# A change to a kernel

A Trainium2 kernel in raw Bass. Each change is traced through the code before it is run; then its result is given, and at the end why.

## The inputs

From the reference program:

~~~python
kernel_name = 'mk_flamingo_gated_d1_seqx_r2_9f6bb4'
~~~

The reference program's inputs, by name, type and shape:

~~~text
x: float32 [2, 2048, 512]
ctx_1024: float32 [2, 154, 512]
g_xattn: float32 [1]
g_ffn: float32 [1]
L0_xattn_wq: float32 [512, 1024]
L0_xattn_wk: float32 [512, 1024]
L0_xattn_wv: float32 [512, 1024]
L0_xattn_wo: float32 [1024, 512]
L0_xattn_bo: float32 [512]
L0_xattn_w1: float32 [512, 2048]
L0_xattn_b1: float32 [2048]
L0_xattn_w2: float32 [2048, 512]
L0_xattn_b2: float32 [512]
L0_xattn_ln1_g: float32 [512]
L0_xattn_ln1_b: float32 [512]
L0_xattn_ln2_g: float32 [512]
L0_xattn_ln2_b: float32 [512]
L0_ffn_Wg: float32 [8, 512]
L0_ffn_W1: float32 [8, 512, 2048]
L0_ffn_b1: float32 [8, 2048]
L0_ffn_W2: float32 [8, 2048, 512]
L0_ffn_b2: float32 [8, 512]
~~~

## The kernel

This version passes the check below. Parts that the changes do not touch are left out, as marked.

~~~python
from contextlib import ExitStack
import concourse.bass as bass
from concourse import mybir
F32 = mybir.dt.float32
F16 = mybir.dt.float16
I32 = mybir.dt.int32
U32 = mybir.dt.uint32
ALU = mybir.AluOpType
ACT = mybir.ActivationFunctionType
AX = mybir.AxisListType.X
P = 128
RSQRT_MAGIC = 1597463007.0
# ... lines 13 to 41 left out
PHASES = DENSE + len(ITEMS)
GROUPS = 8
STEPS = 8
AUX = {"A", "B", "C", "D", "E", "F", "G", "L", "pt", "k", "tt", "cp", "M"}
AUX_ACT = {"A", "B", "C", "D", "E", "G"}
START = (0, 6, 11, 16)
ROUTE = (11, 17, 22, 28)
FRONT = ("m0 m1 D0 E0 A1 N2 W0 W1 W2 W3 B1 W4 W5 W6 W7 C1 r0 r1 F0 D1 E1 A2 N3 u0 f0 Q2 B2 C2 F1 G0 D2 E2 A3 m2 f1 Q3 B3 C3 F2 G1 "
         "D3 E3 m3 f2 w0 W8 W9 F3 G2 w1 f3 W10 W11 W12 W13 W14 W15 G3 n0 w2 w3 w4 w5 a0 r2 r3")
def prologue_schedule():
    out = [("P", i) for i in range(4)] + [("t", i) for i in range(3)] + [("P", i) for i in range(4, 8)]
    out += [("c", 0), ("K", 0)] + [("P", i) for i in range(8, 12)]
    out += [("K", 1), ("V", 0), ("X", 0), ("V", 1), ("K", 2), ("V", 2)]
    out += [("A", 0, 0), ("N", 0, 1), ("Q", 0, 1), ("B", 0, 0), ("C", 0, 0)]
    for e in FRONT.split():
        if e[0] in "mWw":
            out.append((e[0], int(e[1:])))
        elif e[0] in "rua":
            out.append((e[0], 1, int(e[1:])))
        elif e[0] == "n":
            out += [("N", 1, int(e[1:])), ("Q", 1, int(e[1:]))]
        else:
            out.append((e[0], 0, int(e[1:])))
    return out
def turn_tiles(i):
    return [2 * (i % 2), 2 * (i % 2) + 1] if i < HALVES else [0, 1, 2, 3]
def conversions():
    order, at, use = [], {}, {}
    def group(e, m, home, used, g, up, down=None):
        order.append((e, m, home))
        for half, slot in enumerate((up, up if down is None else down)):
            at.setdefault((g + slot // SLOTS, slot % SLOTS), []).append((len(order) - 1, half))
        for i in used:
            use[DENSE + i, m] = len(order) - 1
    g = DENSE - 1
    for n, (e, m) in enumerate(((1, 0), (1, 1), (0, 0), (0, 1), (0, 2), (1, 2), (0, 3), (1, 3), (0, 4), (0, 5), (0, 6))):
        group(e, m, ("r", m) if e else ("w", m), (1,) if e else (0, 4), g, (1, 3, 5, 8, 12, 14, 17, 19, 21, 25, 29)[n])
    g = DENSE
    group(0, 7, ("w", 7), (0, 4), g, 10, 13)
    group(1, 4, ("x", 0), (1,), g, 15, 17)
    group(1, 5, ("z", 0), (1,), g, 20, 21)
    group(1, 6, ("q", 0), (1,), g, 32, 33)
    g = DENSE + 1
    group(1, 7, ("r", 0), (1,), g, 4, 8)
    group(2, 0, ("r", 1), (2,), g, 10, 14)
    group(2, 1, ("r", 2), (2,), g, 18, 20)
    group(2, 2, ("r", 3), (2,), g, 24, 28)
    group(2, 3, ("z", 0), (2, 3), g, 36)
    g = DENSE + 2
    group(2, 4, ("r", 0), (2, 3), g, 6, 8)
    group(2, 5, ("r", 1), (2, 3), g, 12)
    group(2, 6, ("r", 2), (2, 3), g, 18)
    group(2, 7, ("r", 3), (2, 3), g, 21, 22)
    g = DENSE + 3
    for n in range(3):
        group(2, n, ("r", n), (3,), g, (5, 10, 14)[n], (8, 12, 16)[n])
    for m, home in enumerate((("r", 3), ("z", 0), ("r", 0), ("r", 1), ("r", 2), ("w", 0), ("w", 1), ("w", 2))):
        group(1, m, home, (5,), g, (18, 22, 26, 33, 37, 41, 45, 49)[m], (20, 24, 28, 35, 39, 43, 47, 51)[m])
    homes = [("w", m) for m in range(GROUPS)] + [("r", k) for k in range(MW_RING)]
    for n in range(GROUPS * (len(ITEMS) - HALVES)):
        i, m = HALVES + n // GROUPS, n % GROUPS
        group(ITEMS[i][0], m, homes[(n + 3) % len(homes)], (i,), DENSE + i - 1, 24 + 4 * m)
    return order, at, use
def group_order(g):
    return [4, 5, 6, 7, 3, 0, 1, 2] if g == DENSE + 3 else list(range(GROUPS))
def phase_events(g):
    at = [[] for _ in range(SLOTS)]
    def put(p, *events):
        at[p] += events
    def lists(e, b, p):
        for n in range(4):
            put(p + n, ("O", e, b, n))
        put(p + 6, ("M", e, b))
    if g == DENSE - 1:
        put(3, ("th", 0))
        put(6, ("tt", 0))
        put(8, ("cp", 0))
    if 1 <= g < DENSE:
        for j in range(4):
            put(j, ("Y", g - 1, j))
# ... lines 122 to 127 stand in the diff
    if 1 <= g < DENSE:
        put(5, ("y", g - 1))
    if g == HALF_DENSE + 1:
        put(1, ("s1", 0), ("ex", 0), ("s2", 0), ("px", 0))
        for n in range(4):
            put((5, 10, 16, 22)[n], ("pt", 0, n))
    for k, (h, c, d) in enumerate(((5, 24, 27), (5, 28, 31), (6, 1, 5), (6, 6, 11), (6, 12, 16), (6, 17, 22), (6, 23, 26), (6, 27, 30))):
        if g == h:
            put(c, ("kc", 0, k))
            put(d, ("k", 0, k))
    if g + 1 < DENSE:
        for j in range(4):
            b = START[j]
            for off, name in ((2, "B"), (2, "C"), ((4, 3, 3, 4)[j], "d"), ((8, 7, 7, 8)[j], "F"), ((11, 10, 10, 11)[j], "g")):
                if j == 0 and off == 4:
                    put(START[1] - 3, ("N", g + 1, 1), ("Q", g + 1, 1))
                put(b + off, (name, g + 1, j))
                if j in (1, 2) and off == 3:
                    put(b + off, ("N", g + 1, j + 1), ("Q", g + 1, j + 1))
            if j == 0 and g:
                put(1, ("Q", g + 1, 0))
    if g + 1 < DENSE:
        put(11, ("a", g + 1, 2))
        put(16, ("a", g + 1, 3))
    if g + 2 < DENSE:
        for j in range(4):
            put((11, 16, 21, 27)[j], ("r", g + 2, j))
        put(20, ("u", g + 2, 0))
        put(26, ("N", g + 2, 0))
        put(29, ("a", g + 2, 0))
    if g < DENSE - 1:
        put(7, ("u", g + 1, 1))
    if g == DENSE - 1:
        lists(0, 0, 9)
        lists(1, 0, 14)
        lists(2, 0, 20)
        put(15, ("gather", 0))
        put(20, ("gather", 1))
        for n, p in enumerate((23, 24, 27, 28)):
            put(p, ("T", n // 2, n))
    if g == DENSE:
        for j in range(4):
            put(j, ("Y", 7, j))
        put(4, ("y", 7))
        for j in range(4):
# ... lines 173 to 178 stand in the diff
            put(23 + n, ("pt", 1, n))
    for k in range(STEPS):
        for s, name in (((26, 34, 39, 44, 49, 54, 59, 66)[k], "kc"), ((30, 38, 43, 48, 53, 58, 63, 70)[k], "k")):
            if g == DENSE + s // SLOTS:
                put(s % SLOTS, (name, 1, k))
    i = g - DENSE
    if i == 1:
        put(0, ("gather", 2))
        put(22, ("T", 2, 0))
        put(24, ("T", 2, 1))
    if i == 2:
        put(7, ("th", 1))
        put(8, ("tt", 1))
        put(11, ("cp", 1))
        lists(2, 1, 14)
        put(20, ("gather", 3))
        put(27, ("T", 3, 2))
        put(28, ("T", 3, 3))
        lists(0, 1, 24)
    if i == 3:
        lists(1, 1, 0)
        put(0, ("gather", 4))
        put(6, ("gather", 5))
        put(12, ("T", 4, 0))
        put(14, ("T", 4, 1))
    if i == 4:
        lists(3, 0, 0)
        lists(3, 1, 8)
        put(15, ("gather", 6))
        put(18, ("T", 5, 2))
        put(20, ("T", 5, 3))
    if i == 5:
        for q in range(4):
            put(10 + 4 * q, ("T", 6, q))
        lists(4, 0, 0)
        lists(4, 1, 8)
    if i >= HALVES:
        if i + 1 < len(ITEMS):
            put(0, ("gather", i + 1))
            for q in range(4):
                put(13 + 3 * q, ("T", i + 1, q))
        if i + 2 < len(ITEMS):
            for b in range(2):
                lists(ITEMS[i + 2][0], b, 15 + 9 * b)
    if i >= 0:
        put(26, ("pre", i))
    for p in range(SLOTS):
        put(p, *[("v", *n) for n in CONV_AT.get((g, p), [])])
    return at
CONV, CONV_AT, CONV_USE = conversions()
def build(nc, t):
    x_d, ctx_d = t["x"], t["ctx_1024"]
    B, S, D = x_d.shape
    CTX = ctx_d.shape[1]
    INNER = t["L0_xattn_wq"].shape[1]
    MLP = t["L0_xattn_w1"].shape[1]
    E = t["L0_ffn_Wg"].shape[0]
    K = D // P
    CT = INNER // P
    FT = MLP // P
    HD = 64
    NT = B * S // P
    TB = S // P
    CHUNKS = NT // 4
    HALF = CHUNKS // 2
    TOPK = 256
    REST = CTX - P
    assert (D, INNER, MLP, E, B, CHUNKS, 4 * FT * 2) == (512, 1024, 2048, 8, 2, DENSE, 128)
    x_rows = x_d.rearrange("b s d -> (b s) d")
    out_rows = t["out"].rearrange("b s d -> (b s) d")
    z_rows = [nc.dram_tensor(f"z_scratch{b}", (S, 2 * D), F16, kind="Internal").ap() for b in range(B)]
    wp_rows = nc.dram_tensor("wp_scratch", (P, 8192), F16, kind="Internal").ap()
    W1_d, W2_d = t["L0_ffn_W1"], t["L0_ffn_W2"]
    PRO = prologue_schedule()
    PLAN = [phase_events(g) for g in range(PHASES)]
    def walk():
        for g in range(PHASES):
            for p in range(SLOTS):
                yield from PLAN[g][p]
    AUX_ORDER = [e for e in PRO if e[0] in AUX] + [e for e in walk() if e[0] in AUX]
    U = {e: n for n, e in enumerate(AUX_ORDER)}
    A = {e: n for n, e in enumerate(e for e in AUX_ORDER if e[0] in AUX_ACT)}
    PRO_BANK = {"A": ("ph", 0), "G": ("ph", 0), "F": ("ph", 1), "B": ("pa", 0), "C": ("pa", 1), "D": ("py", 2), "E": ("py", 3)}
    LISTS = [e for e in walk() if e[0] == "M"]
    LIST_AT = {e[1:]: n for n, e in enumerate(LISTS)}
    for c in range(CHUNKS):
        for j in range(4):
            assert U["C", c, j] == U["B", c, j] + 1
# ... lines 267 to 299 left out
    with ExitStack() as ctx:
# ... lines 301 to 344 left out
        def two(c, j):
            return j % 2 if c == CHUNKS - 1 else 0
        def z_slot(c, j):
            return (z[:, 0, :], sq[:, :])[two(c, j)]
        def z_parts(c, j):
            if c == CHUNKS - 1 and j > 1:
                return QREG[:, (j - 2) * D:(j - 1) * D].bitcast(F16)
            return (z[:, 1, :], xn[:, :])[two(c, j)].bitcast(F16)
        def zT_slot(c, j):
            turned = zT[:, :, :].rearrange("p k n -> p (k n)").bitcast(F16).rearrange("p (h k n) -> p h k n", h=2, k=K)
            return (turned, xT[:, :, :, :])[two(c, j)]
# ... lines 356 to 362 left out
        rows = sb("rows", [P, 6, D])
# ... lines 364 to 392 left out
        enough = sb("enough", [P, 2], F16)
        count = sb("count", [P, 1])
# ... lines 395 to 416 left out
        py = ctx.enter_context(nc.psum_tensor("py", [P, 4, 512], F32))
        ph = ctx.enter_context(nc.psum_tensor("ph", [P, 2, 512], F32))
        pa = ctx.enter_context(nc.psum_tensor("pa", [P, 2, 512], F32))
        def bank_for(e):
# ... lines 421 to 423 left out
            return pa[:, U[e] % 2, :]
# ... lines 425 to 456 left out
        pe_aux = sem("pe_aux")
# ... lines 458 to 463 left out
        z_hi, z_lo = sem("z_high"), sem("z_split")
        s_zT = [sem(f"z_turned{j}") for j in range(2)]
# ... lines 466 to 476 left out
        s_zst = [sem(f"z_stored{j}") for j in range(2)]
# ... lines 478 to 556 left out
        for name, *i in PRO:
            es = {"c": [("c", n) for n in range(3)], "K": [("K", i[0], h) for h in range(2)],
                  "V": [("V", i[0], h) for h in range(2)]}.get(name, [(name, *i)])
            for e in es:
                if e in KV or e in U:
                    at = ("py", kv_at(e)) if e in KV else PRO_BANK[name]
                    BEFORE[e] = user.get(at)
                    user[at] = e
        KV_ACT = {e: n for n, e in enumerate(e for e in kv_list() if e[0] in ("t", "K", "W"))}
        def row0(c, j):
            return c * (4 * P) + j * P
        def b1m_of(e, f):
            return b1m[:, e * FT + f:e * FT + f + 1]
        def f_of(g, s):
            return 2 * group_order(g)[s // 2] + s % 2
        block = ctx.enter_context(nc.Block())
        @block.sync
        def _(sp):
            def load_piece(i):
                if i >= RAW_RING:
                    sp.wait_ge(raw_lo, i - RAW_RING + 1)
                sp.dma_start(raw_view(i), pieces[i][0]).then_inc(s_raw[i % RAW_RING], 16)
            def load_x(c, j):
                if c:
                    sp.wait_ge(x_used, 4 * c + j - 3)
                sp.dma_start(xin[:, j, :], x_rows[row0(c, j):row0(c, j) + P, :]).then_inc(s_x[j], 16)
            def load_dense(i):
                at = dense_at(i)
                if at >= DENSE_RING:
                    sp.wait_ge(pe_kv, KV["W", CT + at - DENSE_RING] + 1)
                elif i >= DENSE_RING:
                    sp.wait_ge(dn_lo, max(k for k in range(i) if dense_at(k) == at) + 1)
                else:
                    sp.wait_ge(kv_done, KV["t", i] + 1 if i < 3 else KV["c", 2] + 1)
                sp.dma_start(dense_view(i), dense[i][0]).then_inc(s_dn[at], 16)
            def load_group(n):
                e, m, _ = CONV[n]
                if n == 0:
                    sp.wait_ge(tk_cnt, STEPS)
                elif n == 1:
                    for s in (s_xT, s_qT, s_nT):
                        sp.wait_ge(s, 16 * 4 * (CHUNKS - 1))
                else:
                    sp.wait_ge(mw_lo, 2 * n - 2)
                w1s = W1_d[e, :, m * 2 * P:(m + 1) * 2 * P].rearrange("(k p) n -> p k n", p=P)
                w2s = W2_d[e, m * 2 * P:(m + 1) * 2 * P, :].rearrange("(f p) n -> p f n", p=P)
                sp.dma_start(raw_up(n), w1s).then_inc(s_mw[0][n % 2], 16)
                sp.dma_start(raw_down(n), w2s).then_inc(s_mw[1][n % 2], 16)
            for b in range(B):
                sp.dma_start(ctx_t[b], ctx_d[b, 0:P, :]).then_inc(s_ctx, 16)
            sp.wait_ge(s_ctxz, 1)
            for b in range(B):
                sp.dma_start(ctx_t[2][32 * b:32 * b + REST, :], ctx_d[b, P:CTX, :]).then_inc(s_ctx, 16)
            rest = []
            for i, w in enumerate((t["L0_xattn_ln1_g"], t["L0_xattn_ln1_b"], t["L0_xattn_ln2_g"],
                                   t["L0_xattn_ln2_b"], t["L0_xattn_bo"], t["L0_xattn_b2"])):
                rest.append((rows[:, i, :], w.partition_broadcast(P)))
            for i, w in enumerate((t["g_xattn"], t["g_ffn"])):
                rest.append((gate[:, i:i + 1], w.partition_broadcast(P)))
            rest.append((b1raw[:, 0, :], t["L0_ffn_b1"].rearrange("e (f p) -> (e f) p", p=P)))
            rest.append((b1raw[0:FT, 1, :], t["L0_xattn_b1"].rearrange("(f p) -> f p", p=P)))
            rest.append((wgraw, t["L0_ffn_Wg"]))
            for dst, src in rest[:2]:
                sp.dma_start(dst, src).then_inc(s_ln1, 16)
            for name, *i in PRO:
                if name == "P":
                    load_piece(i[0])
                if (name, i[0]) == ("P", 3):
                    for dst, src in rest[2:]:
                        sp.dma_start(dst, src).then_inc(s_const, 16)
                if (name, i[0]) == ("P", 7):
                    for j in range(4):
                        load_x(0, j)
            sp.wait_ge(raw_lo, Q_PIECES)
            sp.dma_start(wo_raw, t["L0_xattn_wo"].rearrange("(c p) n -> p c n", p=P)).then_inc(s_wo, 16)
            for i in range(DENSE_RING):
                load_dense(i)
            sp.wait_ge(pe_kv, KV["V", 2, 1] + 1)
            sp.dma_start(xs, x_rows[4 * P:8 * P, :].rearrange("(j p) n -> p j n", p=P)).then_inc(s_xs, 16)
            for j in range(4):
                load_x(1, j)
                if j == 2:
                    load_dense(DENSE_RING)
            def store_xa(c):
# ... lines 641 to 650 stand in the diff
                elif c == CHUNKS - 1 and j > 1:
                    sp.wait_ge(pe_aux, U["L", c, j - 2] + 1)
                elif c or j:
                    n = 4 * c + j - 1
                    sp.wait_ge(pe_aux, U["L", n // 4, n % 4] + 1)
                sp.wait_ge(z_lo, 4 * c + j + 1)
                sp.dma_start_transpose(out=zT_slot(c, j).rearrange("p h k n -> p (h k) n"),
                                       in_=z_parts(c, j)).then_inc(s_zT[j % 2], 16)
            def load_b2(i):
                if i >= 2:
                    sp.wait_ge(pre_done, PRE[i - 1])
                else:
                    sp.wait_ge(xh_ready, 4 * CHUNKS)
                e = ITEMS[i][0]
                sp.dma_start(mb2[i % 2], t["L0_ffn_b2"][e:e + 1, :].broadcast_to([P, D])).then_inc(s_mb2[i % 2], 16)
            def turn_x(c, j):
                n, before = 4 * (c - 1) + j, 4 * c + j - 1
                sp.wait_ge(x_lo, n + 1)
                sp.wait_ge(pe_aux, U["C", before // 4, before % 4] + 1)
                sp.dma_start_transpose(out=xT[:, :, :, :].rearrange("p h k n -> p (h k) n"), in_=x_parts).then_inc(s_xT, 16)
            def turn_q(c, j):
                n, before = 4 * (c - 1) + j, 4 * c + j - 1
                sp.wait_ge(q_lo, n + 1)
                sp.wait_ge(pe_aux, U["F", before // 4, before % 4] + 1)
                sp.dma_start_transpose(out=qT[:, :, :, :].rearrange("p h c n -> p (h c) n"), in_=q_parts).then_inc(s_qT, 16)
            def both_parts(buf):
                return ARENA[:, buf * 4096 + 2048:buf * 4096 + 4096].bitcast(F16).rearrange("p (k n) -> p k n", k=2 * K)
            def turn_xn(c, j):
                sp.wait_ge(n_lo, 4 * (c - 1) + j + 1)
                if c == 1 and j == 0:
                    sp.wait_ge(dn_lo, max(i for i in range(FILL, FILL + CT) if dense_at(i) >= DENSE_RING + 4) + 1)
                if c >= 2:
                    sp.wait_ge(h_ready, FT * (c - 1))
                sp.dma_start_transpose(out=both_parts(c % 2)[:, :, j * P:(j + 1) * P], in_=n_parts).then_inc(s_nT, 16)
            def turn_tokens(i, q):
                buf, at = x_half(DENSE + i)
                at += P * turn_tiles(i).index(q)
                sp.wait_ge(s_g[q], GATHERED[i, q])
                readers = [g for g in range(DENSE + i) if x_half(g)[0] == buf and 0 <= at - x_half(g)[1] < tokens(g)]
                sp.wait_ge(h_ready, FT * (readers[-1] + 1))
                if i == 2:
                    sp.wait_ge(s2_done, GROUP_END[AT_HOME["x"][0]])
                sp.dma_start_transpose(out=both_parts(buf)[:, :, at:at + P], in_=zg[:, q, :]).then_inc(s_tT[q], 16)
            first, ends = slice(4096, 5120), (slice(0, 4096), slice(5120, 8192))
            sp.wait_ge(kv_done, KV["W", CT + 1] + 1)
            sp.dma_start(wp_rows[:, first], WP1[:, first]).then_inc(s_wst[0], 16)
            for i in (DENSE_RING + 1, FILL, FILL + 1, DENSE_RING + 2, DENSE_RING + 3):
                load_dense(i)
            turn_x(1, 0)
            sp.wait_ge(kv_done, KV["W", B * CT - 1] + 1)
            for part in ends:
                sp.dma_start(wp_rows[:, part], WP1[:, part]).then_inc(s_wst[1], 16)
            for i in range(FILL + 2, FILL + CT):
                load_dense(i)
            for g in range(PHASES):
                if 1 <= g <= DENSE:
                    store_xa(g - 1)
                if g >= DENSE:
                    load_b2(g - DENSE)
                for p in range(SLOTS):
                    if g == 0 and p == 3:
                        for i in range(FILL + CT, FILL + CT + DENSE_RING):
                            load_dense(i)
                    if g == 0 and FILL + CT + DENSE_RING <= p + 9 < len(dense):
# ... lines 715 to 726 stand in the diff
                            turn_q(*i)
                        if name == "g":
                            turn_xn(*i)
                        if name == "T":
                            turn_tokens(*i)
                        if name == "F" and i[0] + 1 < CHUNKS:
                            load_x(i[0] + 1, i[1])
                        if name == "v" and i[1] == 1 and i[0] + 2 < len(CONV):
                            load_group(i[0] + 2)
                if g == HALF - 2:
                    sp.wait_ge(s_wst[0], 16)
                    sp.wait_ge(s_wst[1], 32)
                    sp.wait_ge(pe_aux, U["F", HALF - 1, 3] + 1)
                    sp.dma_start(WQP[:, 8192:16384], wp_rows).then_inc(s_wld, 16)
                if g == DENSE - 2:
                    load_group(0)
                    load_group(1)
            for q in range(4):
                sp.wait_ge(s_sc[q], 16 * SCATTERED[len(ITEMS)][q])
        @block.gpsimd
        def _(pool):
            ch = Chain(pool, s_poolc)
            pool.memset(ctx_t[2], 0.0).then_inc(s_ctxz, 1)
            ch(pool.memset(ident[:, :], 0.0))
            ch(pool.memset(ones16[:, :], 1.0))
            ch(pool.iota(tile_id[:, :], pattern=[[P, TB]], base=0, channel_multiplier=1,
                         allow_small_or_imprecise_dtypes=True))
            ch(pool.memset(below16[:, :], 1.0))
            pool.iota(iota16[:, :], pattern=[[1, TOPK]], base=0, channel_multiplier=0,
                      allow_small_or_imprecise_dtypes=True).then_inc(s_pool0, 1)
            ch.wait()
            pool.affine_select(out=ident[:, :], in_=ident[:, :], compare_op=ALU.not_equal, fill=1.0,
                               base=0, pattern=[[-1, P]], channel_multiplier=1).then_inc(s_pool0, 1)
            pool.affine_select(out=below16[:, :], in_=below16[:, :], compare_op=ALU.is_gt, fill=0.0,
                               base=0, pattern=[[1, P]], channel_multiplier=-1).then_inc(s_pool0, 1)
            pool.iota(bits[:, 3:4], pattern=[[0, 1]], base=0, channel_multiplier=1,
                      allow_small_or_imprecise_dtypes=True).then_inc(s_pool0, 1)
            pool.iota(xh[:, 0:P].bitcast(I32), pattern=[[1, P]], base=P, channel_multiplier=-1,
                      allow_small_or_imprecise_dtypes=True).then_inc(s_pool0, 1)
            for i in (2, 3):
                pool.memset(vctx[i], 0.0).then_inc(s_pool0, 1)
            pool.wait_ge(s_crow, 1)
            for i in range(3):
                pool.wait_ge(ctx_norm, i + 1)
                ch(pool.tensor_tensor(ctx_t[i], ctx_t[i], g1r, ALU.mult))
                ch.wait()
                pool.tensor_tensor(ctx_t[i], ctx_t[i], b1r, ALU.add).then_inc(ctx_aff, 1)
            def norm_affine(c, j):
                pool.wait_ge(normed, 4 * c + j + 1)
                ch(pool.tensor_tensor(xh, xh, g1r, ALU.mult))
                ch.wait()
                pool.tensor_tensor(xh, xh, b1r, ALU.add).then_inc(xh_ready, 1)
            def add_bo(c, j):
                pool.wait_ge(q_made, 4 * c + j + 1)
                pool.tensor_tensor(qb[:, j % 2, :], qb[:, j % 2, :], bor, ALU.add).then_inc(qb_ready, 1)
            def x1_affine(c, j):
                a = acc[c % 2][:, j, :]
                pool.wait_ge(x_used, 4 * c + j + 1)
                pool.tensor_tensor(a, a, tb2r, ALU.add).then_inc(acc_ready, 1)
                pool.wait_ge(xn_norm, 4 * c + j + 1)
                ch(pool.tensor_tensor(xn[:, :], xn[:, :], g2r, ALU.mult))
                ch.wait()
                pool.tensor_tensor(xn[:, :], xn[:, :], b2r, ALU.add).then_inc(xn_ready, 1)
            def widen(b):
                pool.wait_ge(tk_prob, b + 1)
                if b:
                    pool.wait_ge(xn_ready, 4 * CHUNKS)
                else:
                    pool.wait_ge(s_wst[0], 16)
                    pool.wait_ge(s_wst[1], 32)
                for n in range(4):
                    pool.tensor_copy(rep[b][:, 512 * n:512 * n + 512].rearrange("p (t c e) -> p t c e", t=4, c=P // E),
                                     prob_of(b)[:, 4 * n:4 * n + 4, :].unsqueeze(2).broadcast_to([P, 4, P // E, E])
                                     ).then_inc(tk_wide, 1)
            def gather(i):
                e, of = ITEMS[i]
                pool.wait_ge(tk_ids, max(LIST_AT[e, b] for b in of) + 1)
                for s in range(2):
                    pool.wait_ge(s_zst[s], 32 * (HALF if of == (0,) else CHUNKS))
                for n, q in enumerate(turn_tiles(i)):
                    if i < 2:
                        pool.wait_ge(x_used, 4 * CHUNKS)
# ... lines 809 to 812 left out
                    pool.indirect_dma_start(
                        out=zg[:, q, :], out_offset=None, in_=z_rows[at // 2][:, :],
                        in_offset=bass.IndirectOffsetOnAxis(ap=ids[:, e, at:at + 1], axis=0),
                        bounds_check=S - 1, oob_is_err=False).then_inc(s_g[q], 16)
            def scatter(i):
                e, of = ITEMS[i]
                if i == 0:
                    for j in range(4):
                        for k in range(2):
                            pool.wait_ge(s_out[k][j], 16 * HALF)
# ... lines 823 to 827 left out
                    pool.wait_ge(y_evac, EVAC[DENSE + i, y_banks(DENSE + i)[n]])
                    pool.indirect_dma_start(
                        out=out_rows[:, :], out_offset=bass.IndirectOffsetOnAxis(ap=rows_out[:, e, at:at + 1], axis=0),
                        in_=y, in_offset=None, bounds_check=B * S - 1, oob_is_err=True,
                        compute_op=ALU.add).then_inc(s_sc[q], 16)
            def gated_bias(i):
                a, h = staging(i)
                pool.wait_ge(s_mb2[i % 2], 16 * (i // 2 + 1))
                if i < 4 and h == 0:
                    for k in range(4):
                        pool.wait_ge(s_out[a][k], 16 * HALF)
                elif i >= 4:
                    for k in range(4):
                        pool.wait_ge(s_sc[k], 16 * SCATTERED[i - 1][k])
                e, of = ITEMS[i]
                pool.wait_ge(tk_ids, max(LIST_AT[e, b] for b in of) + 1)
                for n, y in enumerate(out_tiles(i)):
                    at = 2 * of[0] + n
                    pool.tensor_tensor(y, mb2[i % 2], gsb[:, e, at:at + 1].broadcast_to([P, D]), ALU.mult).then_inc(pre_done, 1)
            def event(name, *i):
                if name == "N":
                    norm_affine(*i)
                elif name == "pre":
                    gated_bias(*i)
                elif name == "Q":
                    add_bo(*i)
                elif name == ("F" if i[0] else "f"):
                    x1_affine(*i)
                elif name == "gather":
                    gather(*i)
                elif name == "px":
                    widen(*i)
            pool.wait_ge(s_crow, 2)
            norm_affine(0, 0)
            add_bo(0, 0)
            pool.wait_ge(pe_kv, KV["V", 2, 1] + 1)
            pool.memset(mT[:, :, :, :].rearrange("p b c n -> p (b c n)"), 0.0).then_inc(s_mz, 1)
            for e in PRO:
                if e[0] in ("N", "Q", "f") and e not in (("N", 0, 0), ("Q", 0, 0)):
                    event(*e)
            for g in range(PHASES):
                for p in range(SLOTS):
                    for e in PLAN[g][p]:
                        event(*e)
                if g >= DENSE:
                    scatter(g - DENSE)
                ch.reset()
        @block.scalar
        def _(act):
            def piece_hi(i):
                act.wait_ge(s_raw[i % RAW_RING], 16 * (i // RAW_RING + 1))
                dst = pieces[i][1][0]
                act.activation(dst, raw_view(i), ACT.Copy, scale=WS).then_inc(raw_hi, 1)
            def dense_hi(i):
                act.wait_ge(s_dn[dense_at(i)], dense_turn(i))
                act.activation(dense[i][1][0], dense_view(i), ACT.Copy, scale=WS).then_inc(dn_hi, 1)
            def kv_piece(name, i):
                if name == "t":
                    act.wait_ge(pe_kv, KV[name, i] + 1)
                    act.activation(knT[:, 0, :, i * P:(i + 1) * P],
                                   py[:, kv_at((name, i)), :].rearrange("p (k n) -> p k n", k=K),
                                   ACT.Copy).then_inc(act_kv, 1)
                elif name == "K":
                    for h in range(2):
                        act.wait_ge(pe_kv, KV[name, i, h] + 1)
                        if i or h:
                            act.wait_ge(kv_sq, 2 * i + h)
                        act.activation(xn[:, :], py[:, KV[name, i, h] % 4, :], ACT.Square).then_inc(act_kv, 1)
                elif name == "W":
                    act.wait_ge(pe_kv, KV[name, i] + 1)
                    act.activation(wp[i // CT][0][:, i % CT, :], py[:, kv_at((name, i)), :], ACT.Copy,
                                   scale=WS).then_inc(act_kv, 1)
            def aux_hi(e, dst, scale=1.0):
                src = bank_for(e)
                act.wait_ge(pe_aux, U[e] + 1)
                if len(dst.shape) == 3:
                    src = src.rearrange("p (k n) -> p k n", k=dst.shape[1])
                act.activation(dst, src, ACT.Copy, scale=scale).then_inc(act_aux, 1)
            def square(e, n):
                act.wait_ge(pe_aux, U[e] + 1)
# ... lines 908 to 916 stand in the diff
                elif name in ("D", "E"):
                    h = int(name == "E")
                    aux_hi(e, qT[:, 0, 4 * h:4 * h + 4, :])
                elif name == "G":
                    aux_hi(e, xnT[i[0] % 2][0][:, :, i[1] * P:(i[1] + 1) * P])
                elif name == "a":
                    n = 4 * i[0] + i[1] - 4
                    act.wait_ge(xh_ready, n + 5)
                    act.wait_ge(s_xT if n else s_wst[0], 16 * max(n, 1))
                    act.activation(x_parts[:, 0:D], xh, ACT.Copy).then_inc(x_hi, 1)
                elif name == "d":
                    n = 4 * i[0] + i[1] - 4
                    act.wait_ge(aux_done, U["C", *i] + 1)
                    act.wait_ge(s_qT if n else s_wst[1], 16 * (n or 2))
                    act.activation(q_parts[:, 0:INNER], QREG[:, 0:INNER], ACT.Copy).then_inc(q_hi, 1)
                elif name == "g":
                    n = 4 * i[0] + i[1] - 4
                    act.wait_ge(xn_ready, n + 5)
                    act.wait_ge(s_nT if n else s_wst[1], 16 * (n or 2))
                    act.activation(n_parts[:, 0:D], xn[:, :], ACT.Copy).then_inc(n_hi, 1)
                elif name == ("Z" if i[0] < CHUNKS - 1 else "h"):
                    c, j = i
                    act.wait_ge(z_ready, 4 * c + j + 1)
                    if c == CHUNKS - 1 and j == 1:
                        act.wait_ge(n_lo, 4 * (CHUNKS - 1))
                    elif c == CHUNKS - 1 and j > 1:
                        act.wait_ge(pe_aux, U["M", 2, 0] + 1)
                    elif c or j:
                        n = 4 * c + j - 1
                        act.wait_ge(s_zst[n % 2], z_turn(n // 4, n % 4))
                        act.wait_ge(s_zT[n % 2], z_turn(n // 4, n % 4))
                    act.activation(z_parts(c, j)[:, 0:D], z_slot(c, j), ACT.Copy).then_inc(z_hi, 1)
                elif name == "ex":
                    act.wait_ge(tk_sub, i[0] + 1)
                    act.activation(prob_of(i[0]), prob_of(i[0]), ACT.Exp, scale=QK_BACK).then_inc(tk_exp, 1)
                elif name == "v":
                    group_hi(*i)
            def gelu(g, s):
                n, N = g * FT + s, tokens(g)
                act.wait_ge(h_ready, n + 1)
                if n >= 2:
                    act.wait_ge(h_split, n - 1)
                if g < DENSE:
                    act.activation(gf[:, s % 2, :], ph[:, s % 2, :], ACT.Gelu, bias=b1d[:, s:s + 1],
                                   scale=QK_BACK).then_inc(gelu_done, 1)
                else:
                    bias = b1m_of(ITEMS[g - DENSE][0], f_of(g, s))
                    act.activation(gf[:, s % 2, 0:N], ph[:, s % 2, 0:N], ACT.Gelu_apprx_tanh, bias=bias,
                                   scale=QK_BACK).then_inc(gelu_done, 1)
                act.wait_ge(gelu_done, n + 1)
                if n >= 2:
                    act.wait_ge(s2_done, n - 1)
                act.activation(hT[:, s % 2, 0, 0:N], gf[:, s % 2, 0:N], ACT.Copy, scale=HS).then_inc(h_high, 1)
            def group_hi(n, half):
                (at, k), held = CONV[n][2], IN_HOME[n]
                if held is not None:
                    act.wait_ge(s2_done, GROUP_END[held])
                elif at == "w":
                    act.wait_ge(s2_done if half else h_ready, (CHUNKS - 1) * FT + 2 * k + 2)
                elif at == "r" and k >= 2:
                    act.wait_ge(pe_aux, U["F", CHUNKS - 1, 3] + 1)
                elif at == "x":
                    act.wait_ge(h_ready, CHUNKS * FT)
                elif at in ("z", "q"):
                    for i in range(2):
                        act.wait_ge(s_zst[i], z_turn(CHUNKS - 1, 2 + i))
                        act.wait_ge(s_zT[i], z_turn(CHUNKS - 1, 2 + i))
                    act.wait_ge(pe_aux, U["L", CHUNKS - 1, 3] + 1)
                act.wait_ge(s_mw[half][n % 2], 16 * (n // 2 + 1))
                dst, src = (conv_down(n), raw_down(n)) if half else (conv_up(n), raw_up(n))
                act.activation(dst[0], src, ACT.Copy, scale=WS).then_inc(mw_hi, 1)
            for e in PRO:
                if e[0] == "P":
                    piece_hi(e[1])
                elif e[0] in ("t", "K", "W"):
                    kv_piece(*e)
                elif e[0] == "w":
                    dense_hi(e[1])
                elif e[0] == "c":
                    act.wait_ge(s_const, 16 * 9)
# ... lines 997 to 1012 left out
        def _(v):
# ... lines 1014 to 1037 left out
            def aux_lo(e, hi, lo, scale=None):
                src = bank_for(e)
                v.wait_ge(act_aux, A[e] + 1)
# ... lines 1041 to 1044 left out
            def sum_squares(e, h):
                v.wait_ge(act_aux, A[e] + 1)
# ... lines 1047 to 1101 left out
            def add_attention(e):
                _, c, j = e
                x1, a = qb[:, j % 2, :], acc[c % 2][:, j, :]
                v.wait_ge(pe_aux, U[e] + 1)
                v.wait_ge(qb_ready, 4 * c + j + 1)
                STT(x1, bank_for(e), QK_BACK, x1, ALU.mult, ALU.add).then_inc(aux_done, 1)
                v.wait_ge(aux_done, U[e] + 1)
# ... lines 1109 to 1143 left out
            def z_part(c, j):
                v.wait_ge(z_hi, 4 * c + j + 1)
                TT(z_parts(c, j)[:, D:2 * D], z_slot(c, j), z_parts(c, j)[:, 0:D], ALU.subtract).then_inc(z_lo, 1)
# ... lines 1147 to 1155 left out
            def make_z(c, j):
                if c == CHUNKS - 1 and j > 1:
                    v.wait_ge(z_lo, 4 * c + j - 1)
                elif (c or j) and not (c == CHUNKS - 1 and j == 1):
                    v.wait_ge(z_lo, 4 * c + j)
                TS(z_slot(c, j), acc[c % 2][:, j, :], mv3[:, j, 0:1], stat[:, 4, j:j + 1],
                   ALU.subtract, ALU.mult).then_inc(z_ready, 1)
            def shifted(b):
                n = U["L", HALF * b + HALF - 1, 3]
# ... lines 1165 to 1181 left out
            def compare(b, k):
                if k == 0:
                    v.wait_ge(aux_done, U["pt", b, 3] + 1)
# ... lines 1185 to 1189 left out
            def start_search(e):
                _, b, n = e
                v.wait_ge(pe_aux, U[e] + 1)
# ... lines 1193 to 1195 left out
            def search_step(e):
                _, b, k = e
                v.wait_ge(pe_aux, U[e] + 1)
                TS(taken, bank_for(e)[:, 0:1], -1.0, float(1 << shift_of(k)), ALU.add, ALU.mult).then_inc(aux_done, 1)
                v.wait_ge(aux_done, U[e] + 1)
# ... lines 1201 to 1207 left out
            def mark(e):
                b = e[1]
                cs = slice(b * TB * E, (b + 1) * TB * E)
                v.wait_ge(pe_aux, U[e] + 1)
# ... lines 1212 to 1220 left out
            def positions(e):
                b = e[1]
                cs = slice(b * TB * E, (b + 1) * TB * E)
                v.wait_ge(pe_aux, U[e] + 1)
# ... lines 1225 to 1227 left out
                v.wait_ge(aux_done, U[e] + 1)
# ... lines 1229 to 1242 left out
            def one_hots(e, b, n4):
                at = LIST_AT[e, b]
                if n4 == 0 and at:
                    v.wait_ge(pe_aux, U[LISTS[at - 1]] + 1)
# ... lines 1247 to 1252 left out
            def lists_out(ev):
                _, e, b = ev
                v.wait_ge(pe_aux, U[ev] + 1)
# ... lines 1256 to 1259 left out
                v.wait_ge(aux_done, U[ev] + 1)
# ... lines 1261 to 1266 left out
            def event(e):
# ... lines 1268 to 1284 left out
                elif name == "A":
                    aux_lo(e, xT[:, 0, :, :], xT[:, 1, :, :])
                elif name in ("B", "C"):
                    sum_squares(e, int(name == "C"))
                    if name == "C":
# ... lines 1290 to 1308 left out
                elif name == "L":
                    v.wait_ge(pe_aux, U[e] + 1)
# ... lines 1311 to 1482 left out
        def _(pe):
            mm, tr = pe.matmul, pe.transpose
            PASSES = ((0, 0), (0, 1), (1, 0))
            def free_bank(e):
                if U[e] >= 2:
                    pe.wait_ge(aux_done, U[e] - 1)
            def transposes(src, out):
                for k in range(K):
                    n = tr(out[:, k * P:(k + 1) * P], src[:, k * P:(k + 1) * P], ident[:, :])
                n.then_inc(pe_aux, 1)
# ... lines 1493 to 1540 left out
            def event(e):
# ... lines 1542 to 1549 left out
                if name == "A":
                    pe.wait_ge(xh_ready, 4 * i[0] + i[1] + 1)
                    transposes(xh, out)
                elif name in ("B", "C"):
                    h = int(name == "C")
                    if i[0]:
                        pe.wait_ge(s_xT, 16 * (4 * i[0] + i[1] - 3))
                    else:
                        pe.wait_ge(aux_done, U["A", *i] + 1)
                    split_product(out, lambda a, k: xT[:, a, k, :],
                                  lambda b, k: wq[b][:, k, h * 512:(h + 1) * 512], K).then_inc(pe_aux, 1)
                elif name in ("D", "E"):
                    pe.wait_ge(aux_done, U["C", *i] + 1)
                    transposes(qn[:, int(name == "E"), :], out)
                elif name == "F":
                    if i[0]:
                        pe.wait_ge(s_qT, 16 * (4 * i[0] + i[1] - 3))
                    else:
                        pe.wait_ge(aux_done, U["E", *i] + 1)
                    if i[0] == HALF:
                        pe.wait_ge(s_wld, 16)
                    split_product(out, lambda a, k: qT[:, a, k, :], lambda b, k: wp[0][b][:, k, :], CT).then_inc(pe_aux, 1)
# ... lines 1572 to 1574 left out
                elif name == "L":
                    c, j = i
                    pe.wait_ge(s_zT[j % 2], z_turn(c, j))
                    src = zT_slot(c, j)
# ... lines 1579 to 1581 left out
                    x.then_inc(pe_aux, 1)
                elif name == "pt":
# ... lines 1584 to 1587 left out
                    x.then_inc(pe_aux, 1)
                elif name == "k":
                    pe.wait_ge(tk_cnt, i[0] * STEPS + i[1] + 1)
                    mm(out[:, 0:1], same16[:, :], enough[:, 0:1], start=True, stop=True).then_inc(pe_aux, 1)
                elif name == "tt":
                    pe.wait_ge(tk_thr, i[0] + 1)
                    tr(out[:, 0:P], thrT, ident[:, :]).then_inc(pe_aux, 1)
                elif name == "cp":
                    pe.wait_ge(aux_done, U["tt", i[0]] + 1)
# ... lines 1597 to 1599 left out
            def ranks(out, mk):
# ... lines 1601 to 1610 left out
                x.then_inc(pe_aux, 1)
            def one_list(ev, out):
# ... lines 1613 to 1618 left out
                x.then_inc(pe_aux, 1)
            pe.wait_ge(s_pool0, 3)
            def after_user(e):
                if e in KV:
                    pe.wait_ge(kv_done, KV[e] + 1)
                elif e:
                    pe.wait_ge(aux_done, U[e] + 1)
# ... lines 1626 to 1677 left out
            pe.wait_ge(aux_done, U["G", 0, 3] + 1)
# ... lines 1679 to 1719 left out
~~~

## The check

Each version is built for the chip and then run in the instruction-level simulator with its race detector on. The run must end, and the outputs must be finite and agree with the reference within bounds. A version can fail by a data race, a semaphore race, a deadlock, NaN or inf, wrong values, a read of memory that it has not written, or a refusal by the build. The simulator fills memory that was never written with NaN and refuses most reads of bytes that still belong to an earlier tile.

## Change 1, to the kernel above

~~~diff
--- before.py
+++ after.py
@@ -122,6 +122,7 @@
         for j in range(4):
             put((6, 12, 17, 23)[j], ("Z", g - 1, j))
             put((7, 13, 18, 24)[j], ("e", g - 1, j))
+            put((8, 14, 19, 25)[j], ("zs", g - 1, j))
             put(ROUTE[j], ("L", g - 1, j))
     if g + 1 < DENSE:
         put(5, ("a", g + 1, 1))
@@ -173,6 +174,7 @@
             put((5, 6, 8, 10)[j], ("Z", 7, j))
             put((6, 7, 9, 11)[j], ("h", 7, j))
             put((7, 8, 10, 12)[j], ("e", 7, j))
+            put((8, 9, 11, 13)[j], ("zs", 7, j))
             put((12, 14, 16, 18)[j], ("L", 7, j))
         put(19, ("s1", 1), ("ex", 1), ("s2", 1), ("px", 1))
         for n in range(4):
@@ -641,10 +643,6 @@
                 for j in range(4):
                     sp.wait_ge(y_evac, EVAC[c, j])
                     sp.dma_start(out_rows[row0(c, j):row0(c, j) + P, :], acc[c % 2][:, j, :]).then_inc(s_out[c % 2][j], 16)
-            def store_z(c, j):
-                sp.wait_ge(z_lo, 4 * c + j + 1)
-                at = row0(c % HALF, j)
-                sp.dma_start(z_rows[c // HALF][at:at + P, :], z_parts(c, j)).then_inc(s_zst[j % 2], 16)
             def turn_z(c, j):
                 if c == CHUNKS - 1 and j == 1:
                     sp.wait_ge(pe_aux, U["C", c, 3] + 1)
@@ -715,12 +713,7 @@
                         load_dense(p + 9)
                     for name, *i in PLAN[g][p]:
                         if name == "e":
-                            if i[0] < CHUNKS - 1:
-                                store_z(*i)
-                                turn_z(*i)
-                            else:
-                                turn_z(*i)
-                                store_z(*i)
+                            turn_z(*i)
                         if name == "a":
                             turn_x(*i)
                         if name == "d":
@@ -908,9 +901,15 @@
                 if n:
                     act.wait_ge(sq_used, n)
                 act.activation(sq[:, :], bank_for(e), ACT.Square).then_inc(act_aux, 1)
+            def store_z(c, j):
+                act.wait_ge(z_lo, 4 * c + j + 1)
+                at = row0(c % HALF, j)
+                act.dma_start(z_rows[c // HALF][at:at + P, :], z_parts(c, j)).then_inc(s_zst[j % 2], 16)
             def event(e):
                 name, *i = e
-                if name == "A":
+                if name == "zs":
+                    store_z(*i)
+                elif name == "A":
                     aux_hi(e, xT[:, 0, :, :])
                 elif name in ("B", "C"):
                     square(e, 8 * i[0] + 2 * i[1] + (name == "C"))
~~~

### Trace

1. The diff, hunk by hunk.
 - Hunk 1 (phases 1..7, chunk g-1): adds `("zs", g - 1, j)` at slots 8, 14, 19, 25, one after each `e`.
 - Hunk 2 (phase DENSE, chunk 7): adds `("zs", 7, j)` at slots 8, 9, 11, 13, one after `e` at 7, 8, 10, 12.
 - Hunk 3 removes `store_z` from sync: its `z_lo` wait, its read of `z_parts`, its write of `z_rows` and its increment of `s_zst[j % 2]`.
 - Hunk 4: on sync, `e` now only calls `turn_z`.
 - Hunk 5: ScalarE gets `store_z` with the same wait, operands and semaphore, called on `zs`.

2. Is a DMA from the scalar queue legal? The Trainium skill's DMA page makes SP and ACT both HWDGE issuers. The copy is F16 to F16 (`z_parts` is a `.bitcast(F16)` view and `z_rows` is F16), from SBUF to DRAM, with no cast. Shapes are [128, 1024] on both sides, since `z_rows` is `(S, 2 * D)`. The increment is 16. It is legal.

3. Does the new tuple disturb other consumers of the plan? `AUX` and `AUX_ACT` do not hold "zs", so `U`, `A` and the bank parity `U[e] % 2` keep their values. `LISTS` takes only `e[0] == "M"`. Sync compares whole names ("e", "a", "v" and so on). In the pool's `event`, `i[0]` exists and no branch matches. The dispatch heads of VectorE and TensorE, and the main ScalarE loop, are partly left out. The printed ScalarE `event` tests `name == "zs"` first.

4. Are both halves of `z_parts` written before the store reads them? ScalarE writes columns 0:D with `.then_inc(z_hi, 1)`. `z_part` on VectorE waits `z_hi >= 4c+j+1`, writes D:2D and increments `z_lo`. The store waits `act.wait_ge(z_lo, 4 * c + j + 1)`. For (1,0) that is 5 and for (7,3) it is 32. Even ScalarE's own write is ordered through completion: activation, `z_hi`, VectorE, `z_lo`, then the DMA issue. No read-after-write race remains.

5. Can a later write hit `z_parts` during the store? For chunks 0..6 the buffer is `z[:, 1, :]` each time.
 - First trips: `Z(0,0)` has no predecessor. At phase 1, `Z(0,1)` at slot 12 waits `s_zst[0]` and `s_zT[0]` at `z_turn(0,0)`. The store is at slot 8, so it is issued before that wait.
 - Middle: `Z(3,0)` in phase 4, slot 6, waits for (2,3) on `s_zst[1]`. `zs(2,3)` is at phase 3, slot 25.
 - Last: `h(7,0)` at phase 8, slot 6, waits for (6,3), whose store is at phase 7, slot 25.
 ScalarE never reaches its own `s_zst` wait before the issuing instruction.

6. Chunk 7 is tighter, because `h` and `zs` interleave.
 - Slot 6: `h(7,0)`. Slot 7: `h(7,1)`, which writes `xn` after `n_lo >= 28` and has no `s_zst` wait.
 - Slot 8: `zs(7,0)`. Slot 9: the j=1 trip puts `zs(7,1)` before the j=2 trip puts `h(7,2)`.
 - Slot 11: `zs(7,2)`, then `h(7,3)`. Slot 13: `zs(7,3)`.
 `h(7,1)` overtaking `zs(7,0)` is harmless, as the buffers are `xn` and `z[:, 1, :]`. `h(7,2)` and `h(7,3)` use two disjoint D-wide pieces of QREG.

7. Can ScalarE's new block on `z_lo` close a cycle with VectorE? The VectorE dispatch line for `z_part` is left out. The printed waits in `make_z` fit its being at `e`: `Z(7,2)` waits `z_lo >= 29`, the part of (7,0), and `e(7,0)` is one slot earlier.
 - With that placement, `zs(7,0)` at 8 needs VectorE at slot 7, which needs `h(7,0)` at slot 6.
 - `zs(7,1)` at 9 needs `e(7,1)` at 8, which needs `h(7,1)` at 7. `zs(7,2)` at 11 needs `e(7,2)` at 10, which needs `h(7,2)` at 9. `zs(7,3)` at 13 needs slot 12, which needs `h(7,3)` at 11.
 - In earlier chunks, `Z` at 6, `e` at 7 and `zs` at 8 keep the same direction.

8. Could VectorE still be held before `e` by something that ScalarE does only after `zs`, such as a GELU? The loop that interleaves GELU with events is left out. A printed edge of the same length exists: `C(g+1,1)` is at slot 6+2 = 8 and `d(g+1,1)` at 6+3 = 9, where `d` waits `aux_done >= U["C"] + 1`. Likewise C is at 13 and `d` at 14 for j=2. ScalarE therefore already waits at slot p+1 for VectorE work of slot p, in the very slots where `e(g-1,1)` is at 13 and `zs` at 14. For slots 8, 19 and 25 the direction is the same, though the left-out interleaving is not seen. Nothing printed makes a cycle.

9. Do ScalarE's conversions ask for `s_zst` too early? `group_hi` for homes "z" and "q" waits for `z_turn(7, 2 + i)`. The first such event is `group(1, 5, ("z", 0)...)` at phase 8, slot 20, after `zs(7,3)` at slot 13. The "q" home is at slot 32 and later. The order holds.

10. Semaphore counts. Each parity of `s_zst` takes two stores of 16 per chunk, 32 per chunk. `gather` waits `32 * HALF` = 128 or `32 * CHUNKS` = 256, both matching the unchanged number of stores.
 - Could increments of two stores in flight meet a partial count? The skill warns that separate DMAs can fill a shared count. `store(c,2)` follows `Z(c,1)`, which waited for (c,0) on `s_zst[0]`. `store(4,0)` follows `Z(3,3)`, which waited for (3,2). So 128 means chunks 0..3 landed on parity 0. On parity 1, `Z(4,0)` waited for (3,3) before `store(4,1)`.
 - In chunk 7, `store(7,0)` and `store(7,2)` may overlap, but the later waits that count either of them are for the total of 256, which needs every increment. That also closes.

11. Does splitting the queues lose an order? Sync previously issued store then turn for chunks 0..6, and turn then store in chunk 7. Both only read `z_parts`, so their mutual order is immaterial. `turn_z` keeps its own `sp.wait_ge(z_lo, ...)` and its zT-reuse waits. No later sync DMA writes `z_parts` or touches `z_rows`, so later sync DMAs lose no protection with the removed issue. The crossbar transposes all stay on sync, and the DMA page says that a transpose beside ordinary DMAs needs nothing.

12. DRAM readers: `gather` reads `z_rows` after waiting both `s_zst` semaphores, which fire when data has landed. Items 0 and 1, both of half 0, are gathered at phase 7, slots 15 and 20, long after `zs(3,3)` in phase 4. The next gather is at phase 9, slot 0, after phase 8, slot 13. The row targets `row0(c % HALF, j)` are disjoint within each half.

13. Weighing. The riskiest new access is the scalar-queue read of `z_parts` in chunk 7, where buffers change and `h` runs ahead. `act.wait_ge(z_lo, 4 * c + j + 1)` orders its input, and the `s_zst` waits in `group_hi` order the reuse. The residual risk is a cycle through the left-out interleaving, against which the existing C-to-`d` edge argues. The forecast is a pass.

Verdict before the run: it passes the check (chance of passing: 88 in 100).

### Result

The version passed the check. It also gave the right result on a Trainium2 chip.

## Why change 1 passed

A near version failed with a data race:

~~~text
RaceCondition: Serialization hazard (transpose DMA then transpose DMA): the earlier instruction completes at semaphore $158 >= 80 and engine Activation has only waited for $158 >= 64 when the current instruction issues; two descriptor streams (different issuing engines or SWDGE queues) may have crossbar transposes in flight at the same time. On trn2 both complete with status ok while whole source rows can land in the wrong columns of both destinations. Make that engine wait for the value the earlier instruction completes at, its full completion count: a smaller count, or waiting only until the earlier instruction has issued, is not enough.
Earlier instruction:
[cut]
~~~

From that version to this one:

~~~diff
--- before.py
+++ after.py
@@ -644,4 +644,15 @@
                     sp.wait_ge(y_evac, EVAC[c, j])
                     sp.dma_start(out_rows[row0(c, j):row0(c, j) + P, :], acc[c % 2][:, j, :]).then_inc(s_out[c % 2][j], 16)
+            def turn_z(c, j):
+                if c == CHUNKS - 1 and j == 1:
+                    sp.wait_ge(pe_aux, U["C", c, 3] + 1)
+                elif c == CHUNKS - 1 and j > 1:
+                    sp.wait_ge(pe_aux, U["L", c, j - 2] + 1)
+                elif c or j:
+                    n = 4 * c + j - 1
+                    sp.wait_ge(pe_aux, U["L", n // 4, n % 4] + 1)
+                sp.wait_ge(z_lo, 4 * c + j + 1)
+                sp.dma_start_transpose(out=zT_slot(c, j).rearrange("p h k n -> p (h k) n"),
+                                       in_=z_parts(c, j)).then_inc(s_zT[j % 2], 16)
             def load_b2(i):
                 if i >= 2:
@@ -702,4 +713,6 @@
                         load_dense(p + 9)
                     for name, *i in PLAN[g][p]:
+                        if name == "e":
+                            turn_z(*i)
                         if name == "a":
                             turn_x(*i)
@@ -893,19 +906,7 @@
                 at = row0(c % HALF, j)
                 act.dma_start(z_rows[c // HALF][at:at + P, :], z_parts(c, j)).then_inc(s_zst[j % 2], 16)
-            def turn_z(c, j):
-                if c == CHUNKS - 1 and j == 1:
-                    act.wait_ge(pe_aux, U["C", c, 3] + 1)
-                elif c == CHUNKS - 1 and j > 1:
-                    act.wait_ge(pe_aux, U["L", c, j - 2] + 1)
-                elif c or j:
-                    n = 4 * c + j - 1
-                    act.wait_ge(pe_aux, U["L", n // 4, n % 4] + 1)
-                act.wait_ge(z_lo, 4 * c + j + 1)
-                act.dma_start_transpose(out=zT_slot(c, j).rearrange("p h k n -> p (h k) n"),
-                                       in_=z_parts(c, j)).then_inc(s_zT[j % 2], 16)
             def event(e):
                 name, *i = e
                 if name == "zs":
-                    turn_z(*i)
                     store_z(*i)
                 elif name == "A":
~~~

The easiest place to break was the transpose stream. Sync still issues `turn_x`, `turn_q`, `turn_xn`, `turn_tokens` and `turn_z`; ScalarE gained only `act.dma_start(z_rows[...], z_parts(c, j))`, a plain copy. The deciding rule is in both the message and the DMA skill page: crossbar transposes from two issuing engines must be serialized by the full completion count. The skill page adds that a transpose beside ordinary DMAs needs nothing.

The near version moved `turn_z` to ScalarE as `act.dma_start_transpose`. Its message says Activation had waited only for 64 while the earlier transpose completes at 80. The part of the message that lists the instructions is cut, so the pair is inferred. It is likely `turn_q(2, 0)` on `s_qT` against `turn_z(0, 0)`: in phase 1, slot 4, `d` for (2,0) waits 16 * 4 = 64, and its transpose completes at 80. The `zs` event of (0,0) comes at slot 8, before `d` for (2,1) at slot 9 waits for 80. Returning `turn_z` to `sp.dma_start_transpose` leaves one stream.

The store's data is held by `act.wait_ge(z_lo, 4 * c + j + 1)`, and reuse of `z[:, 1, :]` by the `s_zst` waits before the next `Z` or `h`. The near version on a chip: not run.

The trace in hindsight. The forecast was right. Step 11 decided it: "The crossbar transposes all stay on sync". The final weighing ranked the chunk 7 read of `z_parts` as riskiest and did not repeat the stream rule. Recounted: `z_lo` targets 5 and 32, the slots of chunk 7, and the gather totals 32 * 4 = 128 and 32 * 8 = 256 all agree. Steps 3, 7 and 8 rested partly on the left-out VectorE dispatch and ScalarE interleaving, and step 10 on `z_turn`, whose definition is not printed. The pass settles the doubt about a cycle for the built program, and the chip run gave the right result.

To carry over. When a DMA moves between the SP and ACT queues, check whether it is a crossbar transpose: a plain copy needs its data and reuse waits, but a transpose opens a second stream that must wait for the other stream's full completion count.
